# A change to a kernel

A Trainium2 kernel in raw Bass. Each change is traced through the code before it is run; then its result is given, and at the end why.

## The inputs

From the reference program:

~~~python
kernel_name = 'mk_macaron_d1_jaxref_r4_fe6fb5'
~~~

The reference program's inputs, by name, type and shape:

~~~text
L0_attn_u: float32 [2, 1024, 512]
L0_attn_W_in: float32 [2320, 512]
L0_attn_conv_w: float32 [1280, 1, 4]
L0_attn_conv_b: float32 [1280]
L0_attn_dt_bias: float32 [16]
L0_attn_A_log: float32 [16]
L0_attn_D: float32 [16]
L0_attn_norm_w: float32 [1024]
L0_attn_W_out: float32 [512, 1024]
L0_ffn_W_router: float32 [512, 8]
L0_ffn_We_gate: float32 [8, 512, 352]
L0_ffn_We_up: float32 [8, 512, 352]
L0_ffn_We_down: float32 [8, 352, 512]
L0_ffn_Ws_gate: float32 [512, 704]
L0_ffn_Ws_up: float32 [512, 704]
L0_ffn_Ws_down: float32 [704, 512]
~~~

## The kernel

This version passes the check below. Parts that the changes do not touch are left out, as marked.

~~~python
import concourse.bass as bass
from concourse import mybir
P = 128
D = 512
KD = D // P
TOK = 2048
NT = TOK // P
NB = 4
TB = NT // NB
BATCH = 2
BPB = NB // BATCH
TPB = NT // BATCH
NE = 8
FE = 352
# ... lines 15 to 24 stand in the diff
RING = 3
OHN, OHB = 4, 3
# ... lines 27 to 45 stand in the diff
SH_W = [(128, 128, 128), (128, 128, 64)]
SH_AT = [[sum(sum(w) for w in SH_W[:s]) + sum(SH_W[s][:c]) for c in range(NF)] for s in range(NS)]
MIXED = (NS - 1, NF - 1)
SQUARES = KD * FE // P
assert SH_AT[-1][-1] + SH_W[-1][-1] == FS and 2 * SH_W[-1][-1] == P
def square(s, c, part, kc):
    col = 2 * (s * NF + c) + (0 if (s, c) == MIXED else part)
    at = col * KD + kc
# ... lines 54 to 56 left out
DI = HEADS * HD
# ... lines 58 to 60 left out
WU = 256
NWU = 9
# ... lines 63 to 73 left out
PLAN = ("ffn", "mixer", "ffn")
class Chain:
    def __init__(self, eng, sem):
        self.eng, self.sem, self.count = eng, sem, 0
    def mark(self, ins):
        ins.then_inc(self.sem, 1)
        self.count += 1
    def join(self):
        self.eng.wait_ge(self.sem, self.count)
    def step(self, ins):
        self.mark(ins)
        self.join()
def program(nc, x, w_router, w_gate, w_up, w_down, w_in, w_dt, conv, heads, norm_w, w_out, out):
# ... lines 87 to 89 left out
    F, R, B16, U32 = mybir.dt.float32, mybir.dt.float32r, mybir.dt.bfloat16, mybir.dt.uint32
    F16 = mybir.dt.float16
    ACT, ALU, AX = mybir.ActivationFunctionType, mybir.AluOpType, mybir.AxisListType
    def sb(name, shape, dt=F):
        return nc.alloc_sbuf_tensor(name, shape, dt)
    def sem(name):
        return nc.alloc_semaphore(name)
    def each(ap, n):
        return ap.rearrange("p (a o) -> p a o", o=1).broadcast_to([P, ap.shape[1], n])
    def some(ap, n):
        return ap.rearrange("p (o a) -> p o a", o=1).broadcast_to([P, n, ap.shape[1]])
    X = sb("X", [P, NT, D])
    ident = sb("ident", [P, P])
    iota = sb("iota", [P, P])
# ... lines 104 to 117 left out
    r_1 = sb("r_1", [P, NT])
    r_2 = sb("r_2", [P, NT])
    r_val = sb("r_val", [P, TOPK, NT])
    r_exp = sb("r_exp", [P, TOPK, NT])
    r_sum = sb("r_sum", [P, NT, NE], B16)
# ... lines 123 to 133 stand in the diff
    nw = sb("nw", [P, KI])
    negA = sb("negA", [P, HEADS])
    tri = sb("tri", [P, P])
# ... lines 137 to 140 left out
    def placer(start):
        at = [(start + 63) // 64 * 64]
        def place(name, shape, dt=F):
# ... lines 144 to 151 left out
    g_lo, u_lo, d_lo = [None] * RING, [None] * RING, [None] * RING
    g_lo[0] = ff("g_lo0", [P, KD, FE], R)
    u_lo[0] = ff("u_lo0", [P, KD, FE], R)
    d_lo[0] = ff("d_lo0", [P, NF, D], R)
    for m in range(1, RING):
        g_lo[m] = ff(f"g_lo{m}", [P, KD, FE], R)
        u_lo[m] = ff(f"u_lo{m}", [P, KD, FE], R)
    d_hi = [None, None]
    d_lo[1] = ff("d_lo1", [P, NF, D], R)
    d_hi[1] = ff("d_hi1", [P, NF, D], R)
    g_hi = ff("g_hi", [P, 2, KD, FE], R)
    u_hi = ff("u_hi", [P, 2, KD, FE], R)
    d_lo[2] = ff("d_lo2", [P, NF, D], R)
    d_hi[0] = ff("d_hi0", [P, NF, D], R)
    raw_at = [[nc.alloc_sbuf_tensor_at(f"{what}_raw{m}", t[m][:].shape, F, offset=t[m][:].tensor.manual_sbuf_range[0])
# ... lines 167 to 174 stand in the diff
    xs0 = ff("xs0", [P, 2, KD, D], R)
    xs1 = ff("xs1", [P, 2, KD, D], R)
    xs = [xs0, xs1]
    xn_at, xs0_at, xs1_at = (t[:].tensor.manual_sbuf_range[0] for t in (xn, xs0, xs1))
    r_a = ff("r_a", [P, NT, NE])
    r_b = ff("r_b", [P, NT, NE])
    r_top = ff("r_top", [P, NT, NE])
    r_idx = ff("r_idx", [P, NT, NE], U32)
    r_msk = ff("r_msk", [P, TOPK * NT, NE])
    r_cmp = ff("r_cmp", [P, NE, NT])
    spare = [(t[:].tensor.manual_sbuf_range[0], tiles) for t, tiles in ((g_lo[2], 5), (d_lo[2], 3))]
    assert u_lo[2][:].tensor.manual_sbuf_range[1] - spare[0][0] >= 5 * D * 4
    assert d_lo[2][:].tensor.manual_sbuf_range[1] - spare[1][0] >= 3 * D * 4
    tmpT = [nc.alloc_sbuf_tensor_at(f"tmpT{at}_{a}", [P, KD, P], F, offset=at + a * D * 4) for at, tiles in spare
# ... lines 189 to 197 stand in the diff
    oh_hi = nc.alloc_sbuf_tensor_at("oh_hi", [P, OHB, OHN, SLOTS], F16, offset=oh_lo[:].tensor.manual_sbuf_range[1])
    assert oh_hi[:].tensor.manual_sbuf_range[1] <= 229376
    XG = 6
    xg = nc.alloc_sbuf_tensor_at("xg", [P, XG, D], F, offset=xn_at)
    yg01 = nc.alloc_sbuf_tensor_at("yg01", [P, 2, TOPK, D], F, offset=xn_at + 8 * D * 2)
    yg23 = nc.alloc_sbuf_tensor_at("yg23", [P, 2, TOPK, D], F, offset=xn_at + 10 * D * 4)
# ... lines 204 to 209 stand in the diff
    wo = mx("wo", [P, 2, KI, D], R)
    xc = mx("xc", [P, NCH, D])
# ... lines 212 to 229 left out
    S = mx("S", [P, 2, DI])
# ... lines 231 to 246 left out
    mx_x = placer(xs1_at)
    w_hl = mx_x("w_hl", [P, 2, 2, KD, WU], R)
# ... lines 249 to 255 stand in the diff
    assert place_of(acc)[1] <= place_of(yg23)[0] and place_of(yg23)[1] <= place_of(wdt_raw)[0]
    assert place_of(wdt_raw)[0] >= xn_at + 3 * TB * D * 4 and place_of(cs_rows)[1] <= xs0_at
    assert place_of(g_lo[0])[1] <= place_of(zs)[0] + 2 * DI * 4 and place_of(u_lo[0])[1] <= place_of(zs)[0] + 3 * DI * 4
    assert place_of(w_hl) == place_of(xs1)
    bank = [nc.alloc_psum_tensor(f"bank{i}", [P, 512], F) for i in range(8)]
# ... lines 261 to 301 left out
    f_raw = [[sem(f"f_{what}raw{m}") for m in range(RING)] for what in "gud"]
    f_whi = [sem("f_ghi"), sem("f_uhi"), sem("f_dhi")]
    f_wlo = [sem("f_glo"), sem("f_ulo"), sem("f_dlo")]
# ... lines 305 to 312 left out
    t_tp = sem("t_tp")
    t_hi = sem("t_hi")
    t_lo = sem("t_lo")
    e_g = sem("e_g")
    e_u = sem("e_u")
    e_s = sem("e_s")
    e_h = sem("e_h")
    e_t = sem("e_t")
    e_hi = sem("e_hi")
    e_lo = sem("e_lo")
    t_dn = sem("t_dn")
# ... lines 324 to 379 left out
    m_yhi = sem("m_yhi")
    m_ylo = sem("m_ylo")
# ... lines 382 to 394 stand in the diff
    NEXT_ROWS = (2, 0)
    assert [t for at in sorted(ROUTED_AT) for t in range(*ROUTED_AT[at])] == list(range(NT))
# ... lines 397 to 405 left out
        nf, nm = phase_counts(k)
# ... lines 407 to 412 left out
        def after(s, n, each_turn, unit=1):
# ... lines 414 to 417 left out
    with block:
        @block.sync
        def _(sp):
            def load_x(b):
                sp.dma_start(X[:, b * TB:(b + 1) * TB, :], x[:, b * TB:(b + 1) * TB, :]).then_inc(s_x[b], 16)
            load_x(0)
            for dst, src in ((wr, w_router), (cw, conv), (hp, heads), (nw, norm_w)):
                sp.dma_start(dst[:], src).then_inc(s_const, 16)
            def ffn(k):
# ... lines 427 to 433 stand in the diff
                        sp.dma_start(to, w_up[ds].rearrange("o p c n -> p (o c) n")).then_inc(arrived, 16)
# ... lines 435 to 457 stand in the diff
                        sp.wait_ge(m_yg, 2 * (nm * NT - 2 + piece))
                    elif k:
                        wait_residual(sp, k)
# ... lines 461 to 468 left out
                for b in range(NB):
                    sp.wait_ge(n_xn, nf * NT + (2 * TB if nm and b == 0 else (b + 1) * TB))
                    sp.dma_start(token_x[b * TB * P:(b + 1) * TB * P, :].rearrange("(a p) n -> p a n", p=P),
                                 xn[:, b * TB:(b + 1) * TB]).then_inc(d_xn, 16)
                for t in range(2 * TB):
                    sp.wait_ge(n_cp, nf * 2 * TB + t + 1)
                    at = slice(t % TB * P, (t % TB + 1) * P)
# ... lines 476 to 484 stand in the diff
                sp.wait_ge(e_g, (nf + 1) * SLOTS)
                sp.wait_ge(e_u, (nf + 1) * SLOTS)
                sp.dma_start(x_raw[0][:], turned_x[1]).then_inc(b_in[1], 16)
            def mixer(k):
                nf, _ = phase_counts(k)
                sp.wait_ge(t_dn, nf * SLOTS)
                sp.wait_ge(t_tp, nf * SLOTS)
                sp.dma_start(zs[:], w_out.rearrange("a p k n -> p a (k n)")).then_inc(m_wo_raw, 16)
                for j in range(2):
                    sp.dma_start(w_raw[:, j], w_in[j]).then_inc(m_raw[j], 16)
                sp.dma_start(wdt_raw[:], w_dt).then_inc(m_wdt, 16)
                for w in range(2, NB * NWU):
                    sp.wait_ge(m_wlo, w - 1)
                    sp.dma_start(w_raw[:, w % 2], w_in[ORDER[w % NWU]]).then_inc(m_raw[w % 2], 16)
            for k, what in enumerate(PLAN):
                (ffn if what == "ffn" else mixer)(k)
            nf, _ = phase_counts(len(PLAN))
# ... lines 502 to 516 left out
        def _(pool):
# ... lines 518 to 534 left out
            pool.affine_select(out=tri[:], in_=tri[:], compare_op=ALU.is_ge, fill=0.0, base=0,
                               pattern=[[1, P]], channel_multiplier=-1).then_inc(s_ready, 1)
            pool.wait_ge(s_ready, READY)
# ... lines 538 to 544 stand in the diff
                n = tiles.stop - tiles.start
                own.step(pool.tensor_tensor(rstd[:, tiles], rstd[:, tiles], eps[:].broadcast_to([P, n]), ALU.add))
                pool.tensor_tensor(rstd[:, tiles], rstd[:, tiles], mhalf[:, 0:n], ALU.pow).then_inc(signal, 1)
# ... lines 548 to 551 left out
            def ffn(k):
                nf, nm = phase_counts(k)
                g0 = nf * SETS
                weights = lambda s: weights_of(g0, s)
# ... lines 556 to 561 left out
                def gather(n):
                    if n >= XG:
                        pool.wait_ge(t_tp, nf * SLOTS + n - XG + 1)
                    at = TILES[STEPS[n][0]][0] + STEPS[n][1]
# ... lines 566 to 569 left out
                pool.wait_ge(d_xn, (nf + 1) * NB * 16)
                pool.wait_ge(n_tp, (nf + 1) * NT - nm * TB)
# ... lines 572 to 580 stand in the diff
                pool.wait_ge(t_st[0], (nf + 1) * EVEN * 16 + ST0)
                pool.wait_ge(t_st[1], (nf + 1) * ODD * 16 + ST0)
                pool.wait_ge(t_tp, (nf + 1) * SLOTS)
                for t in range(NT):
# ... lines 585 to 590 left out
                    if t >= YG:
                        pool.wait_ge(g_add, (nf * NT + t - YG + 1) * TOPK)
# ... lines 593 to 595 left out
            def mixer(k):
                nf, _ = phase_counts(k)
# ... lines 598 to 686 left out
        def _(act):
# ... lines 688 to 690 left out
            act.activation(wr_hl[:, :, 0:NE], wr[:], ACT.Copy).then_inc(n_whi, 1)
# ... lines 692 to 699 stand in the diff
                    w = zs[:, c // 2, c % 2 * D:(c % 2 + 1) * D]
# ... lines 701 to 704 left out
            def ffn(k):
                nf, nm = phase_counts(k)
                g0, j0 = nf * SETS, nf * JOBS
                mixer_next = PLAN[k + 1:k + 2] == ("mixer",)
                weights = lambda piece, s: weights_of(nf, piece, s)
# ... lines 710 to 717 left out
                def chunk(job, c, par, width, before, between=()):
                    s = (job - j0) // 2 % NS
                    fw = SH_W[s][c]
# ... lines 721 to 723 left out
                    rows = slice(P - fw, P) if (s, c) == MIXED else slice(0, fw)
                    act.activation(gate[0:fw, par, 0:width], bank[par][rows, 0:width], ACT.Silu).then_inc(f_silu, 1)
# ... lines 726 to 728 left out
                    if c == 0 and before:
                        act.wait_ge(*before)
                    split_hi(hT[0:fw, 0, c, 0:width], gate[0:fw, par, 0:width], f_hhi)
                def x_hi(t):
                    act.wait_ge(b_in[t // TB - 2], (nf + 1) * 16)
                    at = slice(t % TB * P, (t % TB + 1) * P)
# ... lines 735 to 751 stand in the diff
                        act.wait_ge(t_st[q], (nf * (EVEN, ODD)[q] + j // 2) * 16 + ST0)
                    act.activation(ys[:, q, a], bank[Y + n % 2][:], ACT.Copy).then_inc(t_y, 1)
                    if a == count - 1:
                        act.wait_ge(t_y, s0 + n + 1)
                        act.dma_start(routed_y[first * P:(first + count) * P, :].rearrange("(a p) n -> p a n", p=P),
                                      ys[:, q, 0:count]).then_inc(t_st[q], 16)
# ... lines 758 to 765 left out
                for job in range(SJ):
# ... lines 767 to 777 left out
                    if job == 0:
                        act.wait_ge(n_sh, nf + 1)
                        act.activation(r_b[:], r_a[:], ACT.Exp).then_inc(n_ex, 1)
# ... lines 781 to 783 left out
                for n in range(SLOTS):
                    hidden(n)
                    if n:
# ... lines 787 to 796 stand in the diff
                for job in range(SJ):
# ... lines 798 to 815 left out
            def mixer(k):
# ... lines 817 to 823 left out
                def turn(i):
# ... lines 825 to 864 left out
                    def z_out(j, u, half):
                        after(m_zp, j * 8 + (u - 5) * 2 + half + 1, 8 * BPB)
                        place = 2 if (u, half) == (NWU - 1, 1) else 6 + half
# ... lines 868 to 955 left out
        def _(dve):
# ... lines 957 to 970 left out
            def lo_half(hl_lo, value, hl_hi, signal):
                dve.tensor_tensor(hl_lo, value, hl_hi.bitcast(F), ALU.subtract).then_inc(signal, 1)
            def block_stats(k, b, *amid):
                if k == 0:
                    dve.wait_ge(s_x[b], 16)
                tiles = range(b * TB, (b + 1) * TB)
# ... lines 977 to 983 left out
            def ffn(k):
                nf, nm = phase_counts(k)
                g0, j0 = nf * SETS, nf * JOBS
                wait_residual(dve, k)
                def x_lo_first(tiles):
                    for t in tiles:
                        b = t // TB
                        at = slice(t % TB * P, (t % TB + 1) * P)
# ... lines 992 to 1002 left out
                def choose():
# ... lines 1004 to 1019 left out
                    dve.tensor_tensor(r_sum[:], r_msk[:, 0:NT], r_msk[:, NT:2 * NT], ALU.add).then_inc(n_msk, 1)
                def place_rows():
                    rank = bank[1][:, 0:NT * NE].rearrange("p (t e) -> p t e", e=NE)
                    dve.wait_ge(n_rank, nf + 1)
                    own.mark(dve.tensor_copy(r_cnt[:], bank[1][:, NT * NE:NT * NE + NE]))
# ... lines 1025 to 1059 stand in the diff
                                                   r_b[:], ALU.mult))
                    own.join()
                    own.step(dve.tensor_reduce(r_pos[:], r_msk[:], AX.X, ALU.add))
                    dve.tensor_copy(slots[:], r_pos[:]).then_inc(n_slot, 1)
                    dve.wait_ge(n_slot, 2 * nf + 1)
                    own.mark(dve.tensor_scalar(r_hl_u[:, 0], slots[:], 7, None, ALU.logical_shift_right))
                    own.mark(dve.tensor_scalar(r_hl_u[:, 1], slots[:], P - 1, None, ALU.bitwise_and))
# ... lines 1067 to 1081 stand in the diff
                    buf = group % OHB
                    if group >= OHB:
# ... lines 1084 to 1093 left out
                def chunk(job, c, par, width, between=lambda: None):
                    s = (job - j0) // 2 % NS
                    fw = SH_W[s][c]
# ... lines 1097 to 1102 left out
                    dve.wait_ge(f_hhi, v + 1)
                    lo = hT[fw:P, 0, c, 0:width] if (s, c) == MIXED else hT[0:fw, 1, c, 0:width]
# ... lines 1105 to 1111 stand in the diff
                    dve.wait_ge(g_add, n_add[0])
                def add_shared(b):
# ... lines 1114 to 1120 left out
                def add_routed(t):
                    dve.wait_ge(g_y[t % YG], (nf * NT // YG + t // YG + 1) * TOPK * 16)
                    for slot in range(TOPK):
                        residual_written()
                        dve.scalar_tensor_tensor(X[:, t, :], yg[t % YG][:, slot], r_val[:, slot, t:t + 1], X[:, t, :],
                                                 ALU.mult, ALU.add).then_inc(g_add, 1)
                        n_add[0] += 1
                def x_lo(t):
                    b, at = (t // TB + 1) % 2, slice(t % TB * P, (t % TB + 1) * P)
                    dve.wait_ge(b_hi, nf * NT + t + 1 - nm * TB)
                    lo_half(xs[b][:, 1, :, at], x_raw[b][:, :, at], xs[b][:, 0, :, at], b_lo1)
                def first_lo(q):
                    dve.wait_ge(l_hi, q + 1)
                    lo_half(xb[:, 1, :, q * P:(q + 1) * P], bank[4 + q][:].rearrange("p (c t) -> p c t", c=KD),
# ... lines 1135 to 1141 stand in the diff
                    dve.wait_ge(e_u, s0 + n + 1)
# ... lines 1143 to 1149 stand in the diff
                    block_stats(k, 0)
# ... lines 1151 to 1202 left out
                for n in range(SLOTS):
                    if n:
# ... lines 1205 to 1214 stand in the diff
                for job in range(SJ):
                    v = (SJ + job) * NF + 1
                    to_mixer = job == SJ - 1 and PLAN[k + 1:k + 2] == ("mixer",)
                    for c in range(NF):
                        chunk(j0 + SJ + job, c, (v + c) % 2, D)
# ... lines 1220 to 1226 left out
                        for q in range(2 * c, 2 * c + 2) if to_mixer and c < 2 else ():
# ... lines 1228 to 1230 left out
                            ln_scale(xn_m[:, q % 2], X[:, q, :], q).then_inc(l_xn, 1)
# ... lines 1232 to 1446 left out
        def _(pe):
# ... lines 1448 to 1466 left out
            def ffn(k):
# ... lines 1468 to 1522 left out
                def gate_up(job, c, par, s0, x_of, width, beside=None, amid=None):
# ... lines 1524 to 1526 left out
                    first = job == j0 and c == 0
# ... lines 1528 to 1532 left out
                    for part, dst in enumerate((bank[par], bank[2 + par])[:parts]):
# ... lines 1534 to 1537 left out
                        for n, (kc, hw, hx) in enumerate(terms):
# ... lines 1539 to 1542 left out
                            piece, later, at = square(s, c, part, kc)
# ... lines 1544 to 1552 left out
                def down(job, c, s, tiles, free, signal):
                    terms = [(0, 0), (0, 1)] if ((job - j0) // 2 % NS, c) == MIXED else HALVES
                    pe.wait_ge(f_hlo, job * NF + (c + 1) + LO0)
                    for a in tiles:
# ... lines 1557 to 1561 left out
                        if c == NF - 1:
                            ins.then_inc(signal, 1)
                n_acc, s0 = nf * 2 * SJ * TB, nf * SLOTS
# ... lines 1565 to 1567 left out
                def place(part):
                    for group in GROUPS_USED[part]:
                        if group == 0:
                            pe.wait_ge(f_acc, n_acc + PLACE_JOB * TB)
                        pe.wait_ge(n_oh, nf * GROUPS + group + 1)
                        for m in range(OHN):
# ... lines 1574 to 1587 stand in the diff
                def hidden_features(n):
                    pe.wait_ge(e_h, s0 + n + 1)
                    for c, (f0, fw) in enumerate(FCH):
                        ins = pe.transpose(bank[HT][0:fw, c * P:(c + 1) * P], gate[:, n % 2, f0:f0 + fw], ident[:])
                    ins.then_inc(e_t, 1)
# ... lines 1593 to 1606 stand in the diff
                transpose_x(range(nm * TB, TB))
                if k == 0:
# ... lines 1609 to 1891 left out
    def by_rows(w, rows=P):
# ... lines 1893 to 1907 left out
    units = np.concatenate([w_in[:, 2 * DI:2 * DI + 2 * P], w_in[:, DI:2 * DI], w_in[:, :DI]], axis=1)
    units = by_rows(units.reshape(D, NWU, WU).transpose(1, 0, 2))
# ... lines 1910 to 1928 left out
def kernel(**inputs):
# ... lines 1930 to 1934 left out
    for name, a in arrange(inputs).items():
        a = np.ascontiguousarray(a)
        arrays[f"in_{name}"] = a
        args.append(nc.dram_tensor(f"in_{name}", a.shape, mybir.dt.from_np(a.dtype), kind="ExternalInput").ap())
# ... lines 1939 to 1942 left out
~~~

## The check

Each version is built for the chip and then run in the instruction-level simulator with its race detector on. The run must end, and the outputs must be finite and agree with the reference within bounds. A version can fail by a data race, a semaphore race, a deadlock, NaN or inf, wrong values, a read of memory that it has not written, or a refusal by the build. The simulator fills memory that was never written with NaN and refuses most reads of bytes that still belong to an earlier tile. The race detector takes semaphore waits and drains, with what follows from them, as order. Queue order serves between TensorE's matmuls and transposes, except in the row-tile case below; on another engine it does not order a compute instruction's write after an earlier compute instruction's read, whatever the distance. It also counts as data races, when nothing orders them, two engines on one PSUM bank and 32-partition quadrant, reads included; two matmuls from different row tiles of one tiling mode into one bank and quadrant; and two Pool instructions in which different Q7 cores both read or both write the same 16 partitions, the cores being counted from each operand's start partition. A wait on an engine's compute instruction covers its earlier compute instructions. Most reads of SBUF or PSUM bytes last written under another tensor's name are refused, padding included.

## Change 1, to the kernel above

~~~diff
--- before.py
+++ after.py
@@ -15,10 +15,12 @@
 NS = 2
 NX = NE + NS
 TOPK = 2
-SLOTS = (TOPK * TOK + NE * (P - 1)) // P
-SMALL = NE - 1
-BIG = (SLOTS - SMALL) // 2
+HP = P // 2
+KINDS = "DSDSDDQDSDSDDQDSDSDSDQD"
+BIG, SMALL, MIX = (KINDS.count(kind) for kind in "DSQ")
+SLOTS = 2 * BIG + SMALL + MIX
 NTL = BIG + SMALL
+NALL = NTL + 2 * MIX
 SJ = NS * NB // 2
 JOBS = SJ + SJ
 SETS = NS + NTL + NS
@@ -27,19 +29,58 @@
 PLACE_JOB = 2
 AHEAD = 4
 GROUPS = TOPK * NT // OHN
-TILES = [(2 * BIG + t // 3, 1) if t % 3 == 2 else (2 * (t - t // 3), 2) for t in range(NTL)]
-STEPS = [(j, a) for j, (_, count) in enumerate(TILES) for a in range(count)]
-assert len(STEPS) == SLOTS and sorted(s + a for s, c in TILES for a in range(c)) == list(range(SLOTS))
-LAST = [n for n, (j, a) in enumerate(STEPS) if a == TILES[j][1] - 1]
-def pieces_at(n):
-    j, a = STEPS[n]
-    if j % 3 == 0:
-        found = [(2, j), (0, j + 1)] if a == 0 else [(1, j + 1), (2, j + 1)]
-    elif j % 3 == 1:
-        found = [(0, j + 1), (1, j + 1)] if a == 0 else [(0, j + 2), (2, j + 1)]
-    else:
-        found = [(1, j + 1)]
-    return [(piece, t) for piece, t in found if t]
+def tiles_of():
+    slot = {"D": 0, "S": 2 * BIG, "Q": 2 * BIG + SMALL}
+    place = {"D": 0, "S": BIG, "Q": NTL}
+    tiles, loads, expert_at = [], list(range(NS)), {}
+    for kind in KINDS:
+        sets = [NS + sum(at >= NS for at in loads)] if kind != "Q" else [min(loads + [0]) - 1 - h for h in range(2)]
+        tiles.append((slot[kind], 2 if kind == "D" else 1, sets))
+        expert_at.update((s, place[kind] + h) for h, s in enumerate(sets))
+        loads += sets
+        slot[kind] += tiles[-1][1]
+        place[kind] += len(sets)
+    return tiles, loads + [NS + NTL, NS + NTL + 1], expert_at
+TILES, LOADS, EXPERT_AT = tiles_of()
+STEPS = [(j, a) for j, (_, count, _) in enumerate(TILES) for a in range(count)]
+assert len(STEPS) == SLOTS and sorted(f + a for f, c, _ in TILES for a in range(c)) == list(range(SLOTS))
+MIXED_AT = [n for n, (j, _) in enumerate(STEPS) if len(TILES[j][2]) == 2]
+STEPS_OF = {s: [n for n, (j, _) in enumerate(STEPS) if s in TILES[j][2]] for _, _, sets in TILES for s in sets}
+STEPS_OF.update({NS + NTL: [SLOTS], NS + NTL + 1: [SLOTS + 2]})
+TURNED = TILES[STEPS[MIXED_AT[0] + 1][0]][2][0]
+def hi_place(s):
+    return (s + (s >= TURNED)) % 2
+def raw_place(s):
+    return LOADS.index(s) % RING
+def raw_times(s):
+    return LOADS.index(s) // RING + 1, len(range(raw_place(s), len(LOADS), RING))
+def raw_before(s):
+    return LOADS[LOADS.index(s) - RING] if LOADS.index(s) >= RING else None
+def whole(n):
+    return sum(at not in MIXED_AT for at in range(n))
+def schedule():
+    mid, late, low = ([[] for _ in range(SLOTS)] for _ in range(3))
+    for s in range(NS + 1, NS + NTL + 2):
+        at, alone = STEPS_OF[s][0], s == NS + NTL or len(STEPS_OF[s]) == 1
+        used = max((STEPS_OF[p][-1] for p in range(NS, s) if hi_place(p) == hi_place(s)), default=-3)
+        freed = STEPS_OF.get(raw_before(s), [-3])[-1]
+        mid[min(max(used, freed + 1, at - 2), SLOTS - 1)].append((0, s))
+        if s > NS + NTL:
+            break
+        ready = max(used, freed) + 1
+        mid[at - 2 if alone and ready <= at - 2 else max(ready, at - 1)].append((1, s))
+        ready = max(used + 2, freed + 3, at - 1)
+        if ready <= min(at, SLOTS - 1):
+            mid[ready].append((2, s))
+        else:
+            late[min(at, SLOTS - 1)].append((2, s))
+        low[at - 1 if at - 1 in MIXED_AT else STEPS_OF[s - 1][0]].append(s)
+    return [sorted(found, key=lambda item: (item[1], item[0])) for found in mid], late, low
+MID, LATER, LOW_AT = schedule()
+assert [s for found in LOW_AT for s in found] == list(range(NS + 1, NS + NTL + 1))
+for piece in range(3):
+    made = [s for n in range(SLOTS) for found in (MID, LATER) for p, s in found[n] if p == piece]
+    assert made == list(range(NS + 1, NS + NTL + (2 if piece == 0 else 1))), (piece, made)
 FCH = [(0, 128), (128, 128), (256, 96)]
 NF = len(FCH)
 FS = NS * FE
@@ -123,11 +164,11 @@
     r_cnt = sb("r_cnt", [P, NE])
     r_end = sb("r_end", [P, 2, 2, 4 + NE])
     r_til = sb("r_til", [P, 2, 4 + NE])
-    r_exp8 = sb("r_exp8", [P, 8, NE])
+    r_exp8 = sb("r_exp8", [P, 20, NE])
     r_pos = sb("r_pos", [P, TOPK * NT])
     slots = sb("slots", [P, TOPK * NT], U32)
-    r_te = sb("r_te", [P, SLOTS])
-    slot_e = sb("slot_e", [P, SLOTS], U32)
+    r_te = sb("r_te", [P, NALL])
+    slot_e = sb("slot_e", [P, NALL], U32)
     stri_b = sb("stri_b", [P, P], B16)
     cw = sb("cw", [P, NCH, TAPS + 1])
     hp = sb("hp", [P, 3 * HEADS])
@@ -167,8 +208,8 @@
                for m in range(RING)] for what, t in (("g", g_lo), ("u", u_lo), ("d", d_lo))]
     def half_of(piece, h, s):
         if h:
-            return (g_lo, u_lo, d_lo)[piece][s % RING][:]
-        return d_hi[s % 2][:] if piece == 2 else (g_hi, u_hi)[piece][:, s % 2]
+            return (g_lo, u_lo, d_lo)[piece][raw_place(s)][:]
+        return d_hi[hi_place(s)][:] if piece == 2 else (g_hi, u_hi)[piece][:, hi_place(s)]
     gate = ff("gate", [P, 2, D])
     hT = ff("hT", [P, 2, NF, D], R)
     xn = ff("xn", [P, NT, D])
@@ -189,9 +230,10 @@
             for a in range(tiles)]
     x_raw = [nc.alloc_sbuf_tensor_at(f"x_raw{b}", [P, KD, D], F, offset=at + KD * D * 4)
              for b, at in enumerate((xs0_at, xs1_at))]
-    r_in = nc.alloc_sbuf_tensor_at("r_in", [P, SLOTS, NE], F, offset=r_idx[:].tensor.manual_sbuf_range[0])
+    r_in = nc.alloc_sbuf_tensor_at("r_in", [P, NALL, NE], F, offset=r_idx[:].tensor.manual_sbuf_range[0])
+    r_far = nc.alloc_sbuf_tensor_at("r_far", [P, NT, NE], F, offset=r_idx[:].tensor.manual_sbuf_range[0])
     r_hl_u = nc.alloc_sbuf_tensor_at("r_hl_u", [P, 2, TOPK * NT], U32, offset=r_cmp[:].tensor.manual_sbuf_range[0])
-    r_out = nc.alloc_sbuf_tensor_at("r_out", [P, SLOTS, NE], F, offset=r_a[:].tensor.manual_sbuf_range[0])
+    r_out = nc.alloc_sbuf_tensor_at("r_out", [P, NALL, NE], F, offset=r_a[:].tensor.manual_sbuf_range[0])
     assert r_out[:].tensor.manual_sbuf_range[1] <= r_idx[:].tensor.manual_sbuf_range[0]
     assert r_in[:].tensor.manual_sbuf_range[1] <= r_cmp[:].tensor.manual_sbuf_range[0]
     oh_lo = nc.alloc_sbuf_tensor_at("oh_lo", [P, OHB, OHN, P], F16, offset=r_a[:].tensor.manual_sbuf_range[0])
@@ -204,6 +246,8 @@
     yg = [yg01[:, 0], yg01[:, 1], yg23[:, 0], yg23[:, 1]]
     ys = nc.alloc_sbuf_tensor_at("ys", [P, 2, 2, D], F, offset=xs0_at)
     xgT = nc.alloc_sbuf_tensor_at("xgT", [P, 2, 2, KD, P], R, offset=xs0_at + 8 * D * 2)
+    xg_f = nc.alloc_sbuf_tensor_at("xg_f", xgT[:].shape, F, offset=xgT[:].tensor.manual_sbuf_range[0])
+    h_f = nc.alloc_sbuf_tensor_at("h_f", hT[:].shape, F, offset=hT[:].tensor.manual_sbuf_range[0])
     mx = placer(arena)
     NQ = TB * HEADS
     zs = mx("zs", [P, TB, DI])
@@ -249,7 +293,7 @@
     pre = mx_x("pre", [P, 2, TAPS - 1 + D])
     place_of = lambda t: t[:].tensor.manual_sbuf_range
     assert place_of(zs)[1] <= place_of(d_lo[0])[1] and place_of(wo)[1] <= place_of(g_hi)[0]
-    assert (SETS - 1) % 2 == 0 and (SETS - 1) % RING == 2
+    assert hi_place(SETS - 1) == 0 and raw_place(SETS - 1) == 2 and raw_place(SETS - 2) == 1
     assert place_of(xc)[0] <= place_of(g_hi)[0] and place_of(u_hi)[0] + KD * FE * 4 <= place_of(xc)[1]
     assert place_of(w_raw)[0] == place_of(xg)[0] and place_of(w_raw)[1] <= place_of(yg01)[0]
     assert place_of(acc)[0] >= place_of(yg01)[1] and place_of(xgT)[1] <= xs1_at
@@ -382,13 +426,13 @@
     m_out = sem("m_out")
     m_res = sem("m_res")
     H0, LO0, ST0 = 2, 2, 1
-    EVEN, ODD = (NTL + 1) // 2, NTL // 2
+    EVEN, ODD = (len(TILES) + 1) // 2, len(TILES) // 2
     HT, XT, Y = 6, 7, 4
     PLACE = 7
     GROUPS_MADE = {0: (3, 4), 1: (5, 6), 2: (7,)}
     GROUPS_USED = [(0, 1, 2), (3,), (4,), (5,), (6,), (7,)]
     assert [g for part in GROUPS_USED for g in part] == list(range(GROUPS))
-    LATE = {n: 2 * TB + a for a, n in enumerate((27, 29, 32, 34))}
+    LATE = {n: 2 * TB + a for a, n in enumerate((24, 26, 29, 31))}
     SECOND = (0, 1, 1, 0)
     ROUTED_AT = {(1, 0): (0, 2), (1, 1): (2, 3), (1, 2): (3, 6), (2, 0): (6, 8), (2, 1): (8, 9), (2, 2): (9, 12),
                  (3, 0): (12, 14), (3, 1): (14, 15), (3, 2): (15, 16)}
@@ -427,7 +471,7 @@
                 nf, nm = phase_counts(k)
                 def load_piece(piece, e, s):
                     ds = bass.ds(e, 1)
-                    to, arrived = raw_at[piece][s % RING][:], f_raw[piece][s % RING]
+                    to, arrived = raw_at[piece][raw_place(s)][:], f_raw[piece][raw_place(s)]
                     if piece == 0:
                         sp.dma_start(to, w_gate[ds].rearrange("o p c n -> p (o c) n")).then_inc(arrived, 16)
                     elif piece == 1:
@@ -435,23 +479,22 @@
                     else:
                         sp.dma_start(to, w_down[ds].rearrange("o p c n -> p (o c) n")).then_inc(arrived, 16)
                 def used(piece, s):
-                    if s < NS:
+                    if 0 <= s < NS:
                         if piece < 2:
                             sp.wait_ge(f_gu, (nf * JOBS + (s + 1) * SJ // NS) * NF)
                         else:
                             sp.wait_ge(f_dn, (nf * 2 * SJ + (s + 1) * SJ // NS) * TB)
                     else:
-                        sp.wait_ge((e_g, e_u, t_dn)[piece], nf * SLOTS + LAST[s - NS] + 1)
+                        sp.wait_ge((e_g, e_u, t_dn)[piece], nf * SLOTS + STEPS_OF[s][-1] + 1)
                 def load(piece, s):
-                    if s >= RING:
-                        used(piece, s - RING)
-                    if s < NS:
+                    if raw_before(s) is not None:
+                        used(piece, raw_before(s))
+                    if 0 <= s < NS:
                         load_piece(piece, NE + s, s)
                     elif s >= NS + NTL:
                         load_piece(piece, NE + s - NS - NTL, s)
                     else:
-                        first, count = TILES[s - NS]
-                        at = first + count - 1
+                        at = EXPERT_AT[s]
                         load_piece(piece, sp.value_load(slot_e[0:1, at:at + 1], min_val=0, max_val=NE - 1), s)
                 for piece in range(3):
                     if k and piece < 2:
@@ -476,9 +519,9 @@
                     sp.dma_start(turned_x[t // TB, :, :, at], tmpT[t][:]).then_inc(b_out, 16)
                 sp.wait_ge(n_slot, 2 * (nf + 1))
                 sp.wait_ge(b_out, (nf + 1) * 2 * TB * 16)
-                for j in range(NTL + NS):
+                for j, s in enumerate(LOADS[NS:]):
                     for piece in range(3):
-                        load(piece, NS + j)
+                        load(piece, s)
                     if j == RING:
                         sp.wait_ge(f_gu, (nf * JOBS + SJ) * NF)
                         sp.dma_start(x_raw[1][:], turned_x[0]).then_inc(b_in[0], 16)
@@ -538,7 +581,7 @@
             def weights_of(g0, s, pieces=range(2)):
                 for piece in pieces:
                     pool.wait_ge(f_whi[piece], g0 + s + 1)
-                    pool.tensor_tensor(half_of(piece, 1, s), raw_at[piece][s % RING][:],
+                    pool.tensor_tensor(half_of(piece, 1, s), raw_at[piece][raw_place(s)][:],
                                        half_of(piece, 0, s).bitcast(F), ALU.subtract)\
                         .then_inc(f_wlo[piece], 1)
             def rsqrt_ln(tiles, signal):
@@ -572,9 +615,9 @@
                 for n in range(AHEAD):
                     gather(n)
                 weights(NS)
-                for n, (j, a) in enumerate(STEPS):
-                    if a == 0:
-                        weights(NS + j + 1)
+                for n in range(SLOTS):
+                    for s in LOW_AT[n]:
+                        weights(s)
                     if n + AHEAD < SLOTS:
                         gather(n + AHEAD)
                 weights_of(g0, NS + NTL + 1, (0,))
@@ -692,8 +735,9 @@
             def split_hi(dst, src, signal):
                 act.activation(dst, src, ACT.Copy).then_inc(signal, 1)
             def weights_of(nf, piece, s):
-                act.wait_ge(f_raw[piece][s % RING], (nf * SETS // RING + s // RING + 1) * 16)
-                split_hi(half_of(piece, 0, s), raw_at[piece][s % RING][:], f_whi[piece])
+                at, (times, each_ffn) = raw_place(s), raw_times(s)
+                act.wait_ge(f_raw[piece][at], (nf * each_ffn + times) * 16)
+                split_hi(half_of(piece, 0, s), raw_at[piece][at][:], f_whi[piece])
             def norm_w_out(chunks):
                 act.wait_ge(m_wo_raw, 16)
                 for c in chunks:
@@ -735,17 +779,21 @@
                     split_hi(xs[(t // TB + 1) % 2][:, 0, :, at], x_raw[(t // TB + 1) % 2][:, :, at], b_hi)
                 s0 = nf * SLOTS
                 def row_hi(n, bk):
+                    if n in MIXED_AT:
+                        return
                     act.wait_ge(t_tp, s0 + n + 1)
                     split_hi(xgT[:, n % 2, 0], bank[bk][:].rearrange("p (c t) -> p c t", c=KD), t_hi)
                 def hidden(n):
                     act.wait_ge(e_g, s0 + n + 1)
                     act.activation(gate[:, n % 2, 0:FE], bank[n % 2][:, 0:FE], ACT.Silu).then_inc(e_s, 1)
                 def hidden_hi(n):
+                    if n in MIXED_AT:
+                        return
                     act.wait_ge(e_t, s0 + n + 1)
                     split_hi(hT[:, 0, :, 0:P], bank[HT][:, 0:NF * P].rearrange("p (c t) -> p c t", c=NF), e_hi)
                 def result(n):
                     j, a = STEPS[n]
-                    first, count = TILES[j]
+                    first, count, _ = TILES[j]
                     q = j % 2
                     act.wait_ge(t_dn, s0 + n + 1)
                     if a == 0:
@@ -787,10 +835,12 @@
                         hidden_hi(n - 1)
                     if n + 1 < SLOTS:
                         row_hi(n + 1, XT)
-                    for piece, t in pieces_at(n):
-                        weights(piece, NS + t)
+                    for piece, s in MID[n]:
+                        weights(piece, s)
                     if n:
                         result(n - 1)
+                    for piece, s in LATER[n]:
+                        weights(piece, s)
                     if n in LATE:
                         x_hi(LATE[n])
                 hidden_hi(SLOTS - 1)
@@ -1025,35 +1075,72 @@
                     dve.tensor_copy(r_a[:], rank).then_inc(n_rcp, 1)
                     dve.wait_ge(n_rcp, nf + 1)
                     own.join()
-                    steps = r_cmp[:]
-                    own.step(dve.tensor_scalar(r_1[:], iota[:, 0:NT], float(P), None, ALU.mult))
-                    own.step(dve.tensor_tensor(steps, each(r_cnt[:], NT), some(r_1[:], NE), ALU.is_gt))
-                    own.mark(dve.tensor_reduce(r_til[:, 1, 4:], steps, AX.X, ALU.add))
-                    own.mark(dve.tensor_reduce(r_til[:, 0, 4:], steps.rearrange("p e (m o) -> p e m o", o=2)[:, :, :, 1],
-                                               AX.X, ALU.add))
+                    units, whole, rem, key, pos, extra, left, want, singles, limit, further, base, delta, delta2 = \
+                        (r_exp8[:, m] for m in range(14))
+                    units_u, whole_u = r_idx[:, 0], r_idx[:, 1]
+                    above = r_cmp[:, :, 0:NE]
+                    pairs, halves = r_til[:, 0, 4:], r_til[:, 1, 4:]
+                    own.mark(dve.tensor_scalar(units, r_cnt[:], float(HP - 1), None, ALU.add))
+                    own.mark(dve.tensor_scalar(whole, r_cnt[:], -1.0, 0.0, ALU.add, ALU.max))
                     own.join()
-                    pairs, odds = r_til[:, 0, 4:], r_til[:, 1, 4:]
-                    own.step(dve.scalar_tensor_tensor(odds, pairs, -2.0, odds, ALU.mult, ALU.add))
+                    own.mark(dve.tensor_copy(units_u, units))
+                    own.mark(dve.tensor_copy(whole_u, whole))
+                    own.join()
+                    own.mark(dve.tensor_scalar(units_u, units_u, 6, None, ALU.logical_shift_right))
+                    own.mark(dve.tensor_scalar(whole_u, whole_u, 8, None, ALU.logical_shift_right))
+                    own.join()
+                    own.mark(dve.tensor_copy(units, units_u))
+                    own.mark(dve.tensor_copy(whole, whole_u))
+                    own.join()
+                    own.mark(dve.tensor_reduce(r_1[:, 0:1], whole, AX.X, ALU.add))
+                    own.step(dve.scalar_tensor_tensor(rem, whole, -4.0, units, ALU.mult, ALU.add))
+                    own.step(dve.scalar_tensor_tensor(key, rem, float(NE), iota[:, 0:NE], ALU.mult, ALU.subtract))
+                    own.step(dve.tensor_tensor(above, some(key, NE), each(key, NE), ALU.is_gt))
+                    own.step(dve.tensor_reduce(pos, above, AX.X, ALU.add))
+                    own.step(dve.tensor_scalar(pos, pos, r_1[:, 0:1], -float(BIG), ALU.add, ALU.add))
+                    own.mark(dve.tensor_scalar(extra, pos, 0.0, None, ALU.is_lt))
+                    own.mark(dve.tensor_scalar(left, pos, 0.0, None, ALU.is_ge))
+                    own.mark(dve.tensor_scalar(want, rem, 4.0, 1.0, ALU.is_ge, ALU.add))
+                    own.join()
+                    own.mark(dve.tensor_tensor(pairs, whole, extra, ALU.add))
+                    own.mark(dve.scalar_tensor_tensor(rem, extra, -4.0, rem, ALU.mult, ALU.add))
+                    own.step(dve.tensor_tensor(want, want, left, ALU.mult))
+                    own.step(dve.tensor_tensor(above, above, some(want, NE), ALU.mult))
+                    own.step(dve.tensor_reduce(pos, above, AX.X, ALU.add))
+                    own.step(dve.tensor_scalar(singles, pos, -1.0, float(SMALL), ALU.mult, ALU.add))
+                    own.step(dve.scalar_tensor_tensor(singles, singles, 0.0, want, ALU.max, ALU.min))
+                    own.step(dve.scalar_tensor_tensor(rem, singles, -2.0, rem, ALU.mult, ALU.add))
+                    own.step(dve.tensor_scalar(halves, rem, 0.0, None, ALU.max))
                     own.step(dve.tensor_tensor(r_end[:, 0, :, 4:], r_til[:, :, 4:], r_til[:, :, 3:3 + NE], ALU.add))
                     own.step(dve.tensor_tensor(r_end[:, 1, :, 4:], r_end[:, 0, :, 4:], r_end[:, 0, :, 2:2 + NE], ALU.add))
                     own.step(dve.tensor_tensor(r_end[:, 0, :, 4:], r_end[:, 1, :, 4:], r_end[:, 1, :, 0:NE], ALU.add))
-                    before, upto, odd_before = r_end[:, 0, 0, 3:3 + NE], r_end[:, 0, 0, 4:], r_end[:, 0, 1, 3:3 + NE]
-                    base, limit, past, odd_at, delta, odd_slot, lower, upper = (r_exp8[:, m] for m in range(8))
+                    before, upto, halves_before = r_end[:, 0, 0, 3:3 + NE], r_end[:, 0, 0, 4:], r_end[:, 0, 1, 3:3 + NE]
+                    halves_upto = r_end[:, 0, 1, 4:]
+                    low, high = ([r_exp8[:, 14 + 2 * m + side] for m in range(3)] for side in range(2))
                     own.mark(dve.tensor_scalar(base, before, float(2 * P), None, ALU.mult))
                     own.mark(dve.tensor_scalar(limit, pairs, float(2 * P), None, ALU.mult))
-                    own.mark(dve.tensor_scalar(past, upto, float(2 * P), None, ALU.mult))
-                    own.mark(dve.tensor_scalar(odd_at, odd_before, -1.0, float(SLOTS - 1), ALU.mult, ALU.add))
-                    own.mark(dve.tensor_scalar(lower, before, 2.0, None, ALU.mult))
-                    own.mark(dve.tensor_scalar(upper, upto, 2.0, None, ALU.mult))
+                    own.mark(dve.tensor_scalar(low[0], before, 1.0, None, ALU.mult))
+                    own.mark(dve.tensor_scalar(high[0], upto, 1.0, None, ALU.mult))
+                    own.mark(dve.tensor_scalar(low[1], pos, float(BIG), None, ALU.add))
+                    own.mark(dve.tensor_scalar(low[2], halves_before, float(BIG + SMALL), None, ALU.add))
+                    own.mark(dve.tensor_scalar(high[2], halves_upto, float(BIG + SMALL), None, ALU.add))
+                    own.mark(dve.tensor_tensor(key, pos, singles, ALU.add))
+                    own.mark(dve.scalar_tensor_tensor(delta, upto, -2.0, pos, ALU.mult, ALU.add))
                     own.join()
-                    own.mark(dve.scalar_tensor_tensor(delta, odd_at, float(P), past, ALU.mult, ALU.subtract))
-                    own.mark(dve.scalar_tensor_tensor(odd_slot, odd_at, 1.0, odds, ALU.add, ALU.mult))
+                    own.mark(dve.tensor_tensor(high[1], low[1], singles, ALU.add))
+                    own.mark(dve.scalar_tensor_tensor(further, singles, float(P), limit, ALU.mult, ALU.add))
+                    own.mark(dve.tensor_scalar(delta, delta, float(2 * BIG), float(P), ALU.add, ALU.mult))
+                    own.mark(dve.scalar_tensor_tensor(delta2, key, -2.0, halves_before, ALU.mult, ALU.add))
+                    own.join()
+                    own.mark(dve.tensor_scalar(delta2, delta2, float(2 * SMALL), float(HP), ALU.add, ALU.mult))
                     own.mark(dve.tensor_tensor(r_top[:], r_a[:], some(limit, NT), ALU.is_ge))
+                    own.mark(dve.tensor_tensor(r_far[:], r_a[:], some(further, NT), ALU.is_ge))
                     own.mark(dve.tensor_tensor(r_b[:], r_a[:], some(base, NT), ALU.add))
                     own.join()
-                    own.mark(dve.tensor_scalar(odd_slot, odd_slot, 1.0, None, ALU.subtract))
                     own.mark(dve.tensor_tensor(r_top[:], r_top[:], some(delta, NT), ALU.mult))
+                    own.mark(dve.tensor_tensor(r_far[:], r_far[:], some(delta2, NT), ALU.mult))
                     own.join()
+                    own.step(dve.tensor_tensor(r_top[:], r_top[:], r_far[:], ALU.add))
                     own.step(dve.tensor_tensor(r_b[:], r_b[:], r_top[:], ALU.add))
                     for slot in range(TOPK):
                         own.mark(dve.tensor_tensor(r_msk[:, slot * NT:(slot + 1) * NT], r_msk[:, slot * NT:(slot + 1) * NT],
@@ -1067,15 +1154,14 @@
                     own.join()
                     own.step(dve.tensor_copy(r_hl[:], r_hl_u[:]))
                 def place_experts():
-                    odd_slot, lower, upper = (r_exp8[:, m] for m in range(5, 8))
+                    low, high = ([r_exp8[:, 14 + 2 * m + side] for m in range(3)] for side in range(2))
                     mine, other = r_in[:], r_out[:]
-                    own.mark(dve.tensor_tensor(mine, each(iota[:, 0:SLOTS], NE), some(lower, SLOTS), ALU.is_ge))
-                    own.mark(dve.tensor_tensor(other, each(iota[:, 0:SLOTS], NE), some(upper, SLOTS), ALU.is_ge))
-                    own.join()
-                    own.step(dve.tensor_tensor(mine, mine, other, ALU.subtract))
-                    own.step(dve.tensor_tensor(other, each(iota[:, 0:SLOTS], NE), some(odd_slot, SLOTS), ALU.is_equal))
-                    own.step(dve.tensor_tensor(mine, mine, other, ALU.add))
-                    own.step(dve.tensor_tensor(mine, mine, some(iota[:, 0:NE], SLOTS), ALU.mult))
+                    own.step(dve.tensor_tensor(mine, each(iota[:, 0:NALL], NE), some(low[0], NALL), ALU.is_ge))
+                    for bound, sign in ((high[0], ALU.subtract), (low[1], ALU.add), (high[1], ALU.subtract),
+                                        (low[2], ALU.add), (high[2], ALU.subtract)):
+                        own.step(dve.tensor_tensor(other, each(iota[:, 0:NALL], NE), some(bound, NALL), ALU.is_ge))
+                        own.step(dve.tensor_tensor(mine, mine, other, sign))
+                    own.step(dve.tensor_tensor(mine, mine, some(iota[:, 0:NE], NALL), ALU.mult))
                     own.step(dve.tensor_reduce(r_te[:], mine, AX.X, ALU.add))
                     dve.tensor_copy(slot_e[:], r_te[:]).then_inc(n_slot, 1)
                 def one_hots(group):
@@ -1105,7 +1191,7 @@
                     lo_half(lo, gate[0:fw, par, 0:width], hT[0:fw, 0, c, 0:width], f_hlo)
                 def down_lo(s):
                     dve.wait_ge(f_whi[2], g0 + s + 1)
-                    lo_half(half_of(2, 1, s), raw_at[2][s % RING][:], half_of(2, 0, s), f_wlo[2])
+                    lo_half(half_of(2, 1, s), raw_at[2][raw_place(s)][:], half_of(2, 0, s), f_wlo[2])
                 n_acc, n_add = [nf * 2 * SJ * TB], [nf * TOPK * NT]
                 def residual_written():
                     dve.wait_ge(f_acc, n_acc[0])
@@ -1135,7 +1221,11 @@
                             xb[:, 0, :, q * P:(q + 1) * P], l_lo)
                 s0 = nf * SLOTS
                 def row_lo(n, bk):
-                    dve.wait_ge(t_hi, s0 + n + 1)
+                    if n in MIXED_AT:
+                        dve.wait_ge(t_tp, s0 + n + 1)
+                        dve.tensor_copy(xg_f[:, n % 2, 0], bank[bk][:].rearrange("p (c t) -> p c t", c=KD))                            .then_inc(t_lo, 1)
+                        return
+                    dve.wait_ge(t_hi, nf * whole(SLOTS) + whole(n) + 1)
                     lo_half(xgT[:, n % 2, 1], bank[bk][:].rearrange("p (c t) -> p c t", c=KD), xgT[:, n % 2, 0], t_lo)
                 def hidden(n):
                     dve.wait_ge(e_s, s0 + n + 1)
@@ -1143,7 +1233,11 @@
                     h = gate[:, n % 2, 0:FE]
                     dve.tensor_tensor(h, h, bank[2 + n % 2][:, 0:FE], ALU.mult).then_inc(e_h, 1)
                 def hidden_lo(n):
-                    dve.wait_ge(e_hi, s0 + n + 1)
+                    if n in MIXED_AT:
+                        dve.wait_ge(e_t, s0 + n + 1)
+                        dve.tensor_copy(h_f[:, 0, :, 0:P], bank[HT][:, 0:NF * P].rearrange("p (c t) -> p c t", c=NF))                            .then_inc(e_lo, 1)
+                        return
+                    dve.wait_ge(e_hi, nf * whole(SLOTS) + whole(n) + 1)
                     lo_half(hT[:, 1, :, 0:P], bank[HT][:, 0:NF * P].rearrange("p (c t) -> p c t", c=NF),
                             hT[:, 0, :, 0:P], e_lo)
                 if not nm:
@@ -1205,10 +1299,14 @@
                         hidden_lo(n - 1)
                     if n + 1 < SLOTS:
                         row_lo(n + 1, XT)
+                    for piece, s in LATER[n - 1] if n else ():
+                        down_lo(s)
                     hidden(n)
-                    for piece, t in pieces_at(n):
+                    for piece, s in MID[n]:
                         if piece == 2:
-                            down_lo(NS + t)
+                            down_lo(s)
+                for piece, s in LATER[SLOTS - 1]:
+                    down_lo(s)
                     if n in LATE:
                         x_lo(LATE[n])
                 hidden_lo(SLOTS - 1)
@@ -1574,14 +1672,29 @@
                             ins = pe.matmul(bank[PLACE][:, 0:SLOTS], oh_lo[:, group % OHB, m], oh_hi[:, group % OHB, m],
                                             start=(group == 0 and m == 0), stop=(group == GROUPS - 1 and m == OHN - 1))
                         ins.then_inc(n_place if group == GROUPS - 1 else n_place_g, 1)
+                def arrived(piece, sets):
+                    for s in sets:
+                        times, each_ffn = raw_times(s)
+                        pe.wait_ge(f_raw[piece][raw_place(s)], (nf * each_ffn + times) * 16)
+                    return [raw_at[piece][raw_place(s)][:] for s in sets]
+                ROWS_OF = (slice(0, HP), slice(HP, P))
                 def project(n, dst, piece, signal):
                     j, a = STEPS[n]
+                    if n in MIXED_AT:
+                        raw = arrived(piece, TILES[j][2])
+                        for kc in range(KD):
+                            for w, rows in zip(raw, ROWS_OF):
+                                ins = pe.matmul(dst[rows, 0:FE], xg_f[:, n % 2, 0, kc, rows], w[:, kc],
+                                                start=(kc == 0), stop=(kc == KD - 1))
+                        ins.then_inc(signal, 1)
+                        return
+                    s = TILES[j][2][0]
                     if a == 0:
-                        pe.wait_ge(f_wlo[piece], g0 + NS + j + 1)
+                        pe.wait_ge(f_wlo[piece], g0 + s + 1)
                     m = 0
                     for kc in range(KD):
                         for hx, hw in HALVES:
-                            ins = pe.matmul(dst[:, 0:FE], xgT[:, n % 2, hx, kc], half_of(piece, hw, NS + j)[:, kc],
+                            ins = pe.matmul(dst[:, 0:FE], xgT[:, n % 2, hx, kc], half_of(piece, hw, s)[:, kc],
                                             start=(m == 0), stop=(m == 3 * KD - 1))
                             m += 1
                     ins.then_inc(signal, 1)
@@ -1593,14 +1706,23 @@
                 def routed_down(n):
                     j, a = STEPS[n]
                     pe.wait_ge(e_lo, s0 + n + 1)
-                    if a == 0:
-                        pe.wait_ge(f_wlo[2], g0 + NS + j + 1)
+                    s = TILES[j][2][0]
+                    if a == 0 and n not in MIXED_AT:
+                        pe.wait_ge(f_wlo[2], g0 + s + 1)
                     if n >= 2:
                         pe.wait_ge(t_y, s0 + n - 1)
+                    if n in MIXED_AT:
+                        raw = arrived(2, TILES[j][2])
+                        for c, (f0, fw) in enumerate(FCH):
+                            for w, rows in zip(raw, ROWS_OF):
+                                ins = pe.matmul(bank[Y + n % 2][rows], h_f[0:fw, 0, c, rows], w[0:fw, c],
+                                                start=(c == 0), stop=(c == NF - 1))
+                        ins.then_inc(t_dn, 1)
+                        return
                     m = 0
                     for c, (f0, fw) in enumerate(FCH):
                         for hh, hw in HALVES:
-                            ins = pe.matmul(bank[Y + n % 2][:], hT[0:fw, hh, c, 0:P], half_of(2, hw, NS + j)[0:fw, c],
+                            ins = pe.matmul(bank[Y + n % 2][:], hT[0:fw, hh, c, 0:P], half_of(2, hw, s)[0:fw, c],
                                             start=(m == 0), stop=(m == 3 * NF - 1))
                             m += 1
                     ins.then_inc(t_dn, 1)
~~~

### Trace

1. The diff, in order:
   - Header: `SLOTS`, `BIG`, `SMALL`, `MIX` come from `KINDS`. New `TILES`, `LOADS`, `EXPERT_AT`, `MIXED_AT`, `hi_place`, `raw_place`, and the schedules `MID`, `LATER`, `LOW_AT`.
   - Buffers: `r_exp8` grows to 20 rows. `r_te`, `slot_e`, `r_in`, `r_out` take `NALL`. `r_far`, `xg_f`, `h_f` are new aliases.
   - `LATE` keys become 24, 26, 29, 31.
   - SP: raw loads follow `LOADS`, with `used` indexed by `STEPS_OF` and `load` by `raw_before` and `EXPERT_AT`.
   - Pool: `weights_of` and its order through `LOW_AT`.
   - ACT: `weights_of` counts, skips for mixed steps, the `MID` and `LATER` order.
   - DVE: slot arithmetic, `place_experts`, `row_lo`, `hidden_lo`, and the step loop with `x_lo`.
   - PE: `project` and `routed_down` with half-column matmuls on raw fp32 weights.

2. Constants. `KINDS` has 23 letters: 13 D, 7 S, 3 Q. So `SLOTS` = 26+7+3 = 36, `NTL` = 20, `NALL` = 26, `SETS` = 24. By hand, step 0-1 is set 2, step 2 is set 3, and steps 3-4 are set 4. The first Q is step 10 (sets -1, -2), the next step 21 (-3, -4), the last step 33 (-5, -6). Steps 34-35 are set 21. `MIXED_AT` = [10, 21, 33] and `TURNED` = 8. `LOADS` has 2+20+6+2 = 30 entries, ten per ring place. `raw_place(23)` = 29%3 = 2, `raw_place(22)` = 28%3 = 1, `hi_place(23)` = 24%2 = 0, so the new assertion holds.

3. Are the raw arrival counts right across FFNs? ACT and PE wait for `(nf * each_ffn + times) * 16`, with `each_ffn` = 10 at every place. The first load has `times` = 1 and wait 16; the last in the first FFN waits 160; the second FFN begins at 176. Within an FFN, SP issues a place's next load only after `used(piece, raw_before(s))`; between FFNs, the `m_yg` or residual waits come first. For set 22, `raw_before` is -5, whose last step is 33, so SP waits for `e_g`, `e_u` or `t_dn` at 34, by piece. One load at a time is in flight per semaphore. That closes.

4. Who writes the operands of the mixed matmuls? DVE writes `xg_f[:, n % 2, 0]` by `tensor_copy` from PSUM with `t_lo`, and `h_f[:, 0, :, 0:P]` with `e_lo`. PE waits for `e_lo` in `routed_down`. Raw weights are written by DMA under the raw name and read under that name, since no lo half is made for negative sets. Outputs `dst[0:64]` and `dst[64:128]` lie in different 32-partition quadrants. As the Trainium skill's PSUM page states, the start flag clears bits by bank and by quadrant written, so the second start does not disturb the first half. All contraction rows match. No fault here.

5. Do `t_hi` and `e_hi` counts still match? ACT skips both at 10, 21, 33. DVE waits for `nf * whole(SLOTS) + whole(n) + 1`. At n=9 that is 10; at n=11 it is 11, after ten earlier increments plus its own; at n=35 it is 33. The counts agree. The local name `whole` inside `place_rows` does not reach `row_lo`.

6. Slot arithmetic. `r_exp8` indices reach 14+2·2+1 = 19, inside 20 rows. `units_u` and `whole_u` are written by copies, joined, shifted, joined and read back under `r_idx`. `r_far` is first written by `is_ge` after those reads have been joined. `r_in` is 26·8·4 = 832 bytes against 1248 before. `r_in` is written by `is_ge` before it is read, and `other` likewise. The chain of `own.join` separates each dependent pair looked at.

7. Schedule of the last down piece. For s=22, `at` = 36, `used` = 32 (set 20), `freed` = 33, `ready` = max(34, 36, 35) = 36. That exceeds `min(36, 35)`, so `(2, 22)` goes to `late[35]`. ACT issues its high half in `LATER[35]`; DVE takes it in `for piece, s in LATER[SLOTS - 1]:` after the step loop. The order and count agree there.

8. The DVE loop body is now compared line by line with the ACT body. ACT keeps, inside `for n in range(SLOTS):`, the lines `if n in LATE:` and `x_hi(LATE[n])`. They run at 24, 26, 29, 31 for tiles 8, 9, 10, 11. On DVE the added lines are
   `for piece, s in LATER[SLOTS - 1]:` / `down_lo(s)`, at the indentation of the step loop, and the unchanged `if n in LATE:` / `x_lo(LATE[n])` now follow inside that new loop. Does `x_lo` still run for these tiles?

9. Run it. Trips n=0, 24 and 35 of the step loop do `hidden_lo`, `row_lo`, earlier `LATER` pieces, `hidden` and `MID` pieces, and nothing with `LATE`. After the loop n stays 35. The new loop makes one trip, for `(2, 22)`. The test `35 in LATE` is false, as the keys are 24, 26, 29, 31. So `x_lo(8)` to `x_lo(11)` are never issued. Each would have written `xs[1][:, 1]` for one tile (b = (8//4+1)%2 = 1) and added one to `b_lo1`.

10. Who needs it? `xs[1]` low halves feed the shared-expert jobs that follow the routed steps: `gate_up` takes `x_of` and runs three products with `hx`. Its wait is among left-out lines, as are other calls of `x_lo`. The printed `x_lo` is the place that increments `b_lo1` for these tiles, and its paired ACT `x_hi` remains, so the consumer expects four increments more per FFN than DVE makes. A PE wait on `b_lo1` before the first of those jobs stays unmet. PE then never produces the gate and up banks, ACT and DVE wait in `chunk`, and the residual waits follow. Any `x_lo` for tiles 12 to 15 that DVE issues in or after those chunks cannot make up the missing count.

11. Could it instead be a read of unwritten bytes? `xs1` low-half bytes hold `x_raw[1]` data loaded by SP, under another name, so a PE that did not wait would be refused that read. A wait on the dedicated signal is the likelier gate, and it blocks first.

12. Weighing. The mixed-tile machinery, the counts and the aliases close. The displaced `x_lo` is certain on every schedule and stops `b_lo1` four short in the first FFN. The forecast is a hang when PE reaches the second half of the shared jobs; a refused read of the low half is the lesser possibility.

Verdict before the run: it deadlocks (chance of passing: 3 in 100).

### Result

The version deadlocked.

~~~text
DeadlockException: Deadlock detected!
simulate(): machine quiescent with 18 timeline(s) still parked — deadlock:
  core 0 I-12431: parked on SemWait { wait: SyncWait { sync_type: semaphore, id: 143, ant_name: Some("b_lo1"), wait_mode: sem_ge_imm, wait_value: Some(4), wait_reg: None }, receive_overhead_ns: 12 }
  core 0 I-1367: parked on SemWait { wait: SyncWait { sync_type: semaphore, id: 182, ant_name: Some("t_dn"), wait_mode: sem_ge_imm, wait_value: Some(36), wait_reg: None }, receive_overhead_ns: 0 }
  core 0 I-2950: parked on SemWait { wait: SyncWait { sync_type: semaphore, id: 184, ant_name: Some("t_st0"), wait_mode: sem_ge_imm, wait_value: Some(193), wait_reg: None }, receive_overhead_ns: 8 }
  core 0 I-4546: parked on SemWait { wait: SyncWait { sync_type: semaphore, id: 179, ant_name: Some("e_t"), wait_mode: sem_ge_imm, wait_value: Some(36), wait_reg: None }, receive_overhead_ns: 8 }
  core 0 I-7351: parked on SemWait { wait: SyncWait { sync_type: semaphore, id: 180, ant_name: Some("e_hi"), wait_mode: sem_ge_imm, wait_value: Some(33), wait_reg: None }, receive_overhead_ns: 7 }
[cut]
~~~

## Trying a fix

Steps 8 to 10 found this fault. The wait for `b_lo1` at 4 is the count that `x_lo(8)` to `x_lo(11)` should supply. `t_dn` and `e_t` at 36 and `e_hi` at 33 belong to step 35, stalled behind it. The message is cut.

~~~diff
--- before.py
+++ after.py
@@ -1306,8 +1306,8 @@
                         if piece == 2:
                             down_lo(s)
+                    if n in LATE:
+                        x_lo(LATE[n])
                 for piece, s in LATER[SLOTS - 1]:
                     down_lo(s)
-                    if n in LATE:
-                        x_lo(LATE[n])
                 hidden_lo(SLOTS - 1)
                 for job in range(SJ):
~~~

`x_lo` runs again in trips 24, 26, 29 and 31, so `b_lo1` gets its four increments. Its wait on `b_hi` needs ACT to pass `result(n - 1)`, whose down product depends on `hidden_lo(n - 1)`, already issued in that trip, so no cycle appears. `down_lo(22)` keeps its place. The later jobs, the mixer and the second FFN had not been reached, so a left-out count there, or a numeric fault, could still show. Chance of passing: 84 in 100.

The patched version passed the check.

The run confirms that the four restored `x_lo` calls free the wait for `b_lo1`, and that the later jobs, the mixer and the second FFN hide no further fault that the check finds. It does not show what a chip does, as the patched version was not run on one. The patch cures the fault: it adds no wait, and gives up no overlap and no part of the change.

## Why change 1 failed

The deciding rule is in the code: a wait for a count needs every increment that makes it up, on whichever engine they are issued.

Before the change, `if n in LATE:` and `x_lo(LATE[n])` stood directly in DVE's step loop, so each key of `LATE` was met by its own trip. No wait or assertion guarded that; only the indentation did.

A chip would hang too, because the Trainium skill's page on debugging hangs names unsatisfiable semaphore waits as a cause.

The trace in hindsight. The forecast was right. Steps 8 and 9 decided it: the captured `if n in LATE:` is tested only with n at 35, and the four `x_lo` calls are never issued. Step 9 is false in details that do not bear on this: trip 0 does no `hidden_lo`, trips 0 and 24 do no earlier `LATER` pieces, trip 35 does no `row_lo`, and trips 0 and 35 do no `MID` pieces on DVE.

Step 10 is false in "ACT and DVE wait in `chunk`". They are parked earlier, in `hidden_hi(35)` on `e_t` 36 and in `hidden_lo(35)` on `e_hi` 33, so PE stopped before it had transposed step 35's features.

Steps 10 and 11 rested on left-out lines, PE's wait and any other `x_lo` calls. The result settles the doubt of step 11: a wait gates the read. The `e_hi` value of 33 also agrees with step 5's count for n = 35.

The failing version did not reach DVE's later work after step 35, the second FFN or the final output values. The patched version ran them and passed.

To carry over. When a diff inserts a loop header above unchanged lines in an unrolled kernel, check by indentation which loop now owns those lines and with what index value. Then recount the increments they make against the waits on their semaphore.
